# A change to a kernel

A Trainium2 kernel in Tile for eight cores. Each change is traced through the code before it is run; then its result is given, and at the end why.

## The inputs

From the reference program:

~~~python
kernel_name = 'mk_adaln_ffn_d2_seqx_r4_0bfec2'
~~~

The reference program's inputs, by name, type and shape, before any split over the cores:

~~~text
x: bfloat16 [64, 64, 1024]
cond_128: bfloat16 [64, 128]
fside_S_0: bfloat16 [64]
L0_cond_weight: bfloat16 [64, 16, 9]
L0_cond_c_weight: bfloat16 [64, 128]
L0_ffn_base_w: bfloat16 [1024, 1024]
L0_ffn_base_b: bfloat16 [1024]
L0_ffn_A: bfloat16 [64, 1024]
L0_ffn_B: bfloat16 [16, 1024, 64]
L0_ffn_router_w: bfloat16 [16, 1024]
L1_cond_W0: bfloat16 [128, 128]
L1_cond_b0: bfloat16 [128]
L1_cond_W1: bfloat16 [128, 128]
L1_cond_b1: bfloat16 [128]
L1_cond_W2: bfloat16 [128, 8]
L1_cond_b2: bfloat16 [8]
L1_cond_weight: bfloat16 [8, 64, 64, 1]
L1_cond_bias_k: bfloat16 [8, 64]
L1_ffn_base_W: bfloat16 [1024, 1024]
L1_ffn_gate_W: bfloat16 [28, 1024]
L1_ffn_lora_A: bfloat16 [28, 8, 1024]
L1_ffn_lora_B: bfloat16 [28, 1024, 8]
~~~

## The kernel

This version passes the check below.

~~~python
from concourse import bass, mybir
from concourse.libnrt import PhysicalAddress, get_dma_mask_from_physical, logical_to_physical_core_id
BF = mybir.dt.bfloat16
F32 = mybir.dt.float32
ALU = mybir.AluOpType
ACT = mybir.ActivationFunctionType
AX = mybir.AxisListType
CORES = ("core_a", "core_b", "hbm")
def input_shard_spec():
    return {
        "x": (CORES, None, None),
        "cond_128": (CORES, None),
        "L0_ffn_base_w": (CORES, None),
        "L0_ffn_A": (CORES, None),
        "L0_ffn_router_w": (CORES, None),
        "L0_ffn_B": (CORES, None, None),
        "L1_ffn_base_W": (CORES, None),
        "L1_ffn_gate_W": (None, CORES),
        "L1_ffn_lora_A": (None, None, CORES),
        "L1_ffn_lora_B": (None, CORES, None),
    }
def kernel(tc, ins, outs):
    nc = tc.nc
    out = outs[0]
    NT = 4
    with (
        nc.allow_low_precision("bf16 activations"),
        nc.allow_non_contiguous_dma("small strided loads"),
        tc.tile_pool(name="const", bufs=1) as cp,
        tc.tile_pool(name="work", bufs=2) as wp,
        tc.tile_pool(name="dr", bufs=2, space=bass.MemoryType.DRAM) as dp,
        tc.tile_pool(name="acc", bufs=4, space=bass.MemoryType.PSUM) as accp,
        tc.tile_pool(name="tp", bufs=2, space=bass.MemoryType.PSUM) as tpp,
        tc.tile_pool(name="sm", bufs=2, space=bass.MemoryType.PSUM) as smp,
    ):
        def acc():
            return accp.tile([128, 512], F32, tag="acc", name="acc")
        def tpb():
            return tpp.tile([128, 1024], BF, tag="tp", name="tpb")
        def sm():
            return smp.tile([128, 512], F32, tag="sm", name="smp")
        def accb():
            return accp.tile([128, 1024], BF, tag="acc", name="accb")
        def ct(shape, dt, name):
            return cp.tile(shape, dt, name=name, tag=name)
        xp = [ct([128, 1032], BF, f"xp{t}") for t in range(NT)]
        cw = ct([64, 144], BF, "cw")
        cwp = ct([64, 23, 16], BF, "cwp")
        nw = cp.tile([128, 1024], BF, name="nw", tag="n2k", bufs=4)
        nar = cp.tile([10, 1024], BF, name="nar", tag="n2k", bufs=4)
        nB = cp.tile([128, 2, 512], BF, name="nB", tag="n2k", bufs=4)
        nW = cp.tile([128, 1024], BF, name="nW", tag="n2k", bufs=4)
        nla = ct([112, 2, 128], BF, "nla")
        ng_ = ct([28, 128], BF, "ng")
        nlb = ct([28, 1024], BF, "nlb")
        nlT = ct([128, 8, 28], BF, "nlT")
        cnat = ct([8, 128], BF, "cnat")
        ccw = ct([64, 128], BF, "ccw")
        fsb = ct([128, 64], BF, "fsb")
        w0 = ct([128, 128], BF, "w0")
        w1 = ct([128, 128], BF, "w1")
        w2 = ct([128, 8], BF, "w2")
        b0 = ct([128, 1], BF, "b0")
        b1 = ct([128, 1], BF, "b1")
        b2 = ct([8, 8], BF, "b2")
        bk = ct([8, 64], BF, "bk")
        wd = ct([128, 4, 64], BF, "wd")
        wd2 = ct([128, 4, 2, 64], BF, "wd2")
        bbb = ct([128, 1024], BF, "bbb")
        T = ct([128, 2, 8, 64], BF, "T")
        ident = ct([128, 128], BF, "ident")
        i64 = ct([128, 64], BF, "i64")
        m16 = ct([128, 16], BF, "m16")
        mg8 = ct([128, 8], BF, "mg8")
        sel = ct([8, 4, 2, 64], BF, "sel")
        Sx = [ct([128, 8, 130], BF, f"Sx{t}") for t in range(NT)]
        BD = ct([128, 4, 128], BF, "BD")
        wz = ct([128, 128], BF, "wz")
        dum = ct([1, 8], BF, "dum")
        W1 = ct([128, 8, 1104], BF, "W1")
        W2 = ct([128, 8, 1024], BF, "W2")
        W3 = ct([128, 8, 1532], BF, "W3")
        S1 = ct([128, 1104], BF, "S1")
        S2 = ct([128, 1024], BF, "S2")
        S3 = ct([128, 1532], BF, "S3")
        OG = [ct([128, 7, 1024], BF, f"OG{t}") for t in range(NT)]
        ots = [ct([128, 1024], BF, f"ot{t}") for t in range(NT)]
        st = {}
        E = mybir.EngineType
        with tc.collective(
            replica_groups=[list(range(8))],
            shared_outs=[W1[:], W2[:], W3[:], *[o[:] for o in OG]],
            sems=17,
        ) as cc, tc.manual_schedule(engines={E.PE, E.DVE, E.Activation, E.Pool, E.SP}):
            xf = ins["x"].rearrange("n c l -> (n c) l")
            la = ins["L1_ffn_lora_A"].rearrange("e r d -> (e r) d")
            def ldx(eng, t):
                eng.dma_start(out=xp[t][:, 4:1028], in_=xf[t * 128:(t + 1) * 128, :])
            nc.sync.dma_start(out=nw[:], in_=ins["L0_ffn_base_w"][:, :])
            nc.sync.dma_start(out=nar[0:8, :], in_=ins["L0_ffn_A"][:, :])
            ldx(nc.sync, 0)
            nc.sync.dma_start(out=nar[8:10, :], in_=ins["L0_ffn_router_w"][:, :])
            nc.sync.dma_start(out=cw[:], in_=ins["L0_cond_weight"].rearrange("o c k -> o (c k)"))
            ldx(nc.sync, 1)
            nc.sync.dma_start(out=w0[:], in_=ins["L1_cond_W0"][:, :])
            nc.sync.dma_start(out=b0[:], in_=ins["L1_cond_b0"][:].unsqueeze(1))
            ldx(nc.sync, 2)
            nc.sync.dma_start(
                out=nB[:], in_=ins["L0_ffn_B"].rearrange("e (p i) r -> p e (i r)", i=8))
            nc.sync.dma_start(out=w1[:], in_=ins["L1_cond_W1"][:, :])
            nc.sync.dma_start(out=b1[:], in_=ins["L1_cond_b1"][:].unsqueeze(1))
            ldx(nc.sync, 3)
            nc.gpsimd.memset(ident[:], 0.0)
            nc.gpsimd.affine_select(
                out=ident[:], in_=ident[:], compare_op=ALU.not_equal, fill=1.0, base=0,
                pattern=[[-1, 128]], channel_multiplier=1)
            nc.gpsimd.dma_start(out=cnat[:], in_=ins["cond_128"][:, :])
            nc.gpsimd.dma_start(out=ccw[:], in_=ins["L0_cond_c_weight"][:, :])
            nc.gpsimd.dma_start(out=fsb[:], in_=ins["fside_S_0"][:].partition_broadcast(128))
            nc.gpsimd.dma_start(out=w2[:], in_=ins["L1_cond_W2"][:, :])
            nc.gpsimd.dma_start(out=b2[:], in_=ins["L1_cond_b2"][:].partition_broadcast(8))
            nc.gpsimd.dma_start(out=bk[:], in_=ins["L1_cond_bias_k"][:, :])
            nc.vector.memset(wz[:], 0.0)
            nc.vector.memset(dum[:], 0.0)
            nc.vector.memset(cwp[:], 0.0)
            for t in range(NT):
                nc.vector.memset(xp[t][:, 0:4], 0.0)
                nc.vector.memset(xp[t][:, 1028:1032], 0.0)
            nc.vector.memset(BD[:], 0.0)
            nc.vector.tensor_tensor(out=i64[:], in0=ident[:, 0:64], in1=ident[:, 64:128], op=ALU.add)
            nc.vector.reduce_sum(out=m16[:], in_=ident[:].rearrange("p (g c) -> p c g", c=16), axis=AX.X)
            nc.vector.reduce_sum(out=mg8[:], in_=ident[:].rearrange("p (g c) -> p g c", c=16), axis=AX.X)
            nc.scalar.activation(out=dum[:], in_=dum[:], func=ACT.Gelu)
            nc.gpsimd.memset(sel[:], 1.0)
            nc.gpsimd.affine_select(
                out=sel[:], in_=sel[:], compare_op=ALU.is_equal, fill=0.0, base=0,
                pattern=[[-2, 4], [-1, 2], [0, 64]], channel_multiplier=1)
            nc.gpsimd.memset(S3[96:128, 1276:1532], 0.0)
            pz = sm()
            for i in range(26):
                nc.tensor.matmul(pz[:, 0:128], lhsT=wz[:], rhs=wz[:], start=True, stop=True)
            nwv = nw[:].rearrange("o (j p) -> o p j", p=8)
            narv = nar[:].rearrange("o (j p) -> o p j", p=8)
            S1v = S1[:].rearrange("j (p f) -> j p f", p=8)
            p1 = [accb(), accb()]
            for p in range(8):
                nc.tensor.transpose(p1[p // 4][:, p % 4 * 128:(p % 4 + 1) * 128], nwv[:, 7 - p, :], ident[:])
            p1b = tpb()
            for p in range(8):
                nc.tensor.transpose(p1b[:, p * 10:(p + 1) * 10], narv[:, 7 - p, :], ident[0:10, 0:10])
            nc.scalar.copy(out=S1v[:, 0:4, 0:128], in_=p1[0][:, 0:512].rearrange("j (p f) -> j p f", p=4))
            nc.vector.tensor_copy(out=S1v[:, 4:8, 0:128], in_=p1[1][:, 0:512].rearrange("j (p f) -> j p f", p=4))
            nc.vector.tensor_copy(out=S1v[:, :, 128:138], in_=p1b[:, 0:80].rearrange("j (p f) -> j p f", p=8))
            nc.vector.tensor_copy(out=cwp[:, 7:16, :], in_=cw[:].rearrange("o (c k) -> o k c", k=9))
            for h in range(2):
                lo, hi = h * 552, (h + 1) * 552
                inc = cc.remote_dma_broadcast_einops(
                    W1[:, :, lo:hi], S1[:, lo:hi], remote_sem=cc.sems[h], repeat="R p f -> S p R f")
                cc.wait_inc(cc.sems[h], inc, acquire=[W1[:, :, lo:hi]])
            nB2 = cp.tile([128, 8, 128], BF, name="nB2", tag="n2k", bufs=4)
            nc.gpsimd.tensor_copy(out=nB2[:].rearrange("p i (e r) -> p i e r", e=2),
                                  in_=nB[:].rearrange("p e (i r) -> p i e r", i=8))
            def toeplitz():
                pT = tpb()
                for u in range(16):
                    nc.tensor.transpose(
                        pT[:, u * 64:(u + 1) * 64], cwp[:, u:u + 8, :].rearrange("o u c -> o (u c)"), ident[0:64, 0:64])
                nc.vector.tensor_copy(out=T[:].rearrange("p b u o -> p (b u o)"), in_=pT[:])
            def late_loads():
                nc.gpsimd.dma_start(
                    out=wd[:], in_=ins["L1_cond_weight"].rearrange("(h k) o i u -> (k o) h (i u)", k=2))
                nc.gpsimd.dma_start(out=nW[:], in_=ins["L1_ffn_base_W"][:, :])
                nc.gpsimd.dma_start(out=nla[:], in_=la.rearrange("(q p) d -> p q d", q=2))
                nc.gpsimd.dma_start(out=ng_[:], in_=ins["L1_ffn_gate_W"][:, :])
                nc.gpsimd.dma_start(out=nlb[:], in_=ins["L1_ffn_lora_B"].rearrange("e o r -> e (o r)"))
                nc.gpsimd.dma_start(out=bbb[:], in_=ins["L0_ffn_base_b"][:].partition_broadcast(128))
            def shard2():
                p2 = accb()
                for i in range(8):
                    nc.tensor.transpose(p2[:, i * 128:(i + 1) * 128], nB2[:, i, :], ident[:])
                S2v = S2[:].rearrange("k (o i) -> k i o", i=8)
                p2v = p2[:].rearrange("k (i o) -> k i o", i=8)
                nc.scalar.mul(out=S2v, in_=p2v, mul=0.5)
                inc = cc.remote_dma_broadcast_einops(W2[:], S2[:], remote_sem=cc.sems[2], repeat="R p f -> S p R f")
                cc.wait_inc(cc.sems[2], inc, acquire=[W2[:]])
            def send_w3(k, lo, hi):
                inc = cc.remote_dma_broadcast_einops(
                    W3[:, :, lo:hi], S3[:, lo:hi], remote_sem=cc.sems[k], repeat="R p f -> S p R f")
                cc.wait_inc(cc.sems[k], inc, acquire=[W3[:, :, lo:hi]])
            def shard3a():
                p3 = tpb()
                for c in range(8):
                    nc.tensor.transpose(p3[:, c * 128:(c + 1) * 128], nW[:, c * 128:(c + 1) * 128], ident[:])
                nc.scalar.copy(out=S3[:, 0:1024], in_=p3[:])
                send_w3(3, 0, 1024)
            def shard3b():
                p3b = tpb()
                nlv = nlb[:].rearrange("e (o r) -> e r o", r=8)
                for r in range(8):
                    nc.tensor.transpose(p3b[:, 512 + r * 28:512 + (r + 1) * 28], nlv[:, r, :], ident[0:28, 0:28])
                for q in range(2):
                    nc.tensor.transpose(p3b[:, q * 112:(q + 1) * 112], nla[:, q, :], ident[0:112, 0:112])
                nc.tensor.transpose(p3b[:, 224:252], ng_[:], ident[0:28, 0:28])
                nc.vector.tensor_copy(out=nlT[:], in_=p3b[:, 512:736].rearrange("o (r e) -> o r e", r=8))
                nc.vector.tensor_copy(out=S3[:, 1024:1276], in_=p3b[:, 0:252])
            def shard3c():
                p3c = tpb()
                for q in range(2):
                    nc.tensor.transpose(
                        p3c[0:112, q * 128:(q + 1) * 128],
                        nlT[:, 4 * q:4 * q + 4, :].rearrange("o r e -> o (r e)"), ident[:])
                nc.vector.tensor_scalar_mul(out=S3[0:112, 1276:1532], in0=p3c[0:112, 0:256], scalar1=2.0)
                send_w3(4, 1024, 1532)
            cT = ct([128, 72], BF, "cT")
            ctxb = ct([128, 8, 64], F32, "ctxb")
            def ctx():
                pc = smp.tile([128, 1024], BF, tag="sm", name="pc")
                nc.tensor.transpose(pc[:, 0:8], cnat[:], ident[0:8, 0:8])
                nc.tensor.transpose(pc[:, 8:72], ccw[:], ident[0:64, 0:64])
                nc.vector.tensor_copy(out=cT[:], in_=pc[:, 0:72])
            def ctx2():
                px = acc()
                for n in range(8):
                    nc.tensor.matmul(px[:, n * 64:(n + 1) * 64], lhsT=cT[:, n:n + 1].broadcast_to([128, 128]), rhs=cT[:, 8:72], start=True, stop=True)
                nc.vector.tensor_tensor(
                    out=ctxb[:], in0=px[:].rearrange("p (n o) -> p n o", n=8),
                    in1=fsb[:].unsqueeze(1).broadcast_to([128, 8, 64]), op=ALU.add)
            def mlp(i):
                w, b = ((w0, b0), (w1, b1))[i]
                h = cT[:, 0:8] if i == 0 else st["h"]
                ph = sm()
                nc.tensor.matmul(ph[:, 0:8], lhsT=w[:], rhs=h, start=True, stop=True)
                hT_ = ct([128, 8], BF, f"hmlp{i}")
                nc.scalar.activation(out=hT_[:], in_=ph[:, 0:8], func=ACT.Gelu, bias=b[:])
                st["h"] = hT_[:]
            def att_l():
                pa = sm()
                nc.tensor.matmul(pa[0:8, 0:8], lhsT=st["h"], rhs=w2[:], start=True, stop=True)
                al = ct([8, 8], F32, "al")
                nc.vector.tensor_tensor(out=al[:], in0=pa[0:8, 0:8], in1=b2[:], op=ALU.add)
                am = ct([8, 1], F32, "am")
                nc.vector.reduce_max(out=am[:], in_=al[:], axis=AX.X)
                nc.vector.tensor_scalar_mul(out=am[:], in0=am[:], scalar1=-1.0)
                ae = ct([8, 8], F32, "ae")
                asum = ct([8, 1], F32, "asum")
                nc.scalar.activation(out=ae[:], in_=al[:], func=ACT.Exp, bias=am[:], accum_out=asum[:])
                st["ae"] = ae, asum
            def att_s():
                ae, asum = st["ae"]
                nc.vector.reciprocal(out=asum[:], in_=asum[:])
                att = ct([8, 8], BF, "att")
                nc.vector.tensor_scalar_mul(out=att[:], in0=ae[:], scalar1=asum[:])
                st["att"] = att
            aggb = ct([128, 8, 64], F32, "aggb")
            attT = ct([8, 8], BF, "attT")
            D = ct([128, 4, 8, 64], BF, "D")
            def att_t():
                pt = tpb()
                nc.tensor.transpose(pt[0:8, 0:8], st["att"][:], ident[0:8, 0:8])
                nc.vector.tensor_copy(out=attT[:], in_=pt[0:8, 0:8])
            def att_b():
                ps = sm()
                for c in range(4):
                    nc.tensor.matmul(ps[:, c * 8:(c + 1) * 8], lhsT=sel[:, c, :, :].rearrange("k h o -> k (h o)"),
                                     rhs=attT[:], start=True, stop=True)
                pb = acc()
                for n in range(8):
                    nc.tensor.matmul(pb[:, n * 64:(n + 1) * 64], lhsT=attT[:, n:n + 1].broadcast_to([8, 128]), rhs=bk[:], start=True, stop=True)
                attb = ct([128, 4, 8], BF, "attb")
                nc.vector.tensor_copy(out=attb[:], in_=ps[:, 0:32].rearrange("p (c n) -> p c n", c=4))
                nc.scalar.copy(out=aggb[:], in_=pb[:].rearrange("p (n o) -> p n o", n=8))
                st["attb"] = attb
            def mix_d(c):
                nc.gpsimd.tensor_tensor(
                    out=D[:, c, :, :], in0=i64[:].unsqueeze(1).broadcast_to([128, 8, 64]),
                    in1=st["attb"][:, c, :].unsqueeze(2).broadcast_to([128, 8, 64]), op=ALU.mult)
            def mix_w():
                pg = acc()
                for c in range(4):
                    nc.tensor.matmul(pg[:], lhsT=wd2[:, c, :, :].rearrange("p d i -> p (d i)"),
                                     rhs=D[:, c, :, :].rearrange("p n o -> p (n o)"), start=(c == 0), stop=(c == 3))
                pgv = pg[:].rearrange("p (t n o) -> p t n o", t=4, n=2)
                nc.vector.tensor_copy(out=BD[0:64, :, 0:64], in_=pgv[0:64, :, 0, :])
                nc.scalar.copy(out=BD[64:128, :, 64:128], in_=pgv[64:128, :, 1, :])
            xb = [xp[t][:, 4:1028] for t in range(NT)]
            def bias_x(t):
                nc.gpsimd.tensor_tensor(out=xb[t], in0=xb[t], in1=bbb[:], op=ALU.add)
            def copy(fast, dst, src):
                if fast:
                    nc.vector.tensor_copy(out=dst, in_=src)
                else:
                    nc.scalar.copy(out=dst, in_=src)
            hT = [ct([128, 8, 128], BF, f"hT{t}") for t in range(NT)]
            def conv_a(t):
                pq = accb()
                for q in range(8):
                    nc.tensor.transpose(pq[:, q * 128:(q + 1) * 128], xp[t][:, q:q + 1024:8], ident[:])
                xT = wp.tile([128, 8, 8, 16], BF, tag="xT", name="xT")
                pv = pq[:].rearrange("j (q n c) -> j q n c", q=8, n=8)
                xv = xT[:].rearrange("j n q c -> j q n c")
                ed = wp.tile([128, 8, 16], BF, tag="ed", name="ed")
                nc.vector.tensor_tensor(
                    out=ed[:], in0=xp[t][:, 1024:1032].unsqueeze(2).broadcast_to([128, 8, 16]),
                    in1=m16[:].unsqueeze(1).broadcast_to([128, 8, 16]), op=ALU.mult)
                copy(t == 0, xv, pv)
                st["xT", t] = xT
                st["ed", t] = ed
            def conv_b(t):
                xT = st["xT", t]
                pq2 = tpb()
                for n in range(8):
                    nc.tensor.transpose(
                        pq2[:, n * 128:(n + 1) * 128], xT[:, n, :, :].rearrange("j q c -> j (q c)"), ident[:])
                pe = sm()
                nc.tensor.matmul(pe[:, 0:8], lhsT=st["ed", t][:].rearrange("p q c -> p (q c)"), rhs=mg8[:],
                                 start=True, stop=True)
                pv2 = pq2[:].rearrange("p (n j) -> p n j", n=8)
                copy(t < 2, Sx[t][:, :, 0:128], pv2)
                nc.vector.tensor_copy(out=Sx[t][:, :, 128:129], in_=pe[:, 0:8].unsqueeze(2))
            def conv_mm(t):
                for n in range(2):
                    po = acc()
                    for g in range(4):
                        for b in range(2):
                            nc.tensor.matmul(
                                po[:, g * 128:(g + 1) * 128].rearrange("j (p o) -> j p o", p=8),
                                lhsT=Sx[t][:, 4 * n + g, b:b + 128],
                                rhs=T[:, b, :, 16 * g:16 * g + 16], start=(b == 0), stop=(b == 1))
                    nc.vector.tensor_tensor(
                        out=hT[t][:, :, n * 64:(n + 1) * 64].rearrange("j p (g o) -> j g p o", g=4),
                        in0=po[:].rearrange("j (g p o) -> j g p o", g=4, p=8),
                        in1=ctxb[:, 2 * t + n, :].rearrange("j (g o) -> j g o", g=4).unsqueeze(2)
                        .broadcast_to([128, 4, 8, 16]),
                        op=ALU.add)
            W1v = W1[:].rearrange("j r (p f) -> j r p f", p=8)
            x1 = [cp.tile([128, 1024], BF, name=f"x1{t}", tag="n2k", bufs=4) for t in range(NT)]
            yT = [ct([128, 8, 128], BF, f"yT{t}") for t in range(3)]
            def topk_gate(lg, n, eps, out):
                m8 = wp.tile([128, 8], F32, tag="m8", name="m8")
                nc.vector.max(out=m8[:], in_=lg)
                nm = wp.tile([128, 1], F32, tag="nm", name="nm")
                nc.vector.tensor_scalar_mul(out=nm[:], in0=m8[:, 0:1], scalar1=-1.0)
                E = wp.tile([128, n], F32, tag=f"E{n}", name="E")
                Z = wp.tile([128, 1], F32, tag="Z", name="Z")
                Ev = E[:].rearrange("p (a b) -> p a b", b=lg.shape[2]) if len(lg.shape) == 3 else E[:]
                nc.scalar.activation(out=Ev, in_=lg, func=ACT.Exp, bias=nm[:], accum_out=Z[:])
                s = wp.tile([128, 1], F32, tag="s", name="s")
                nc.vector.scalar_tensor_tensor(
                    out=out, in0=lg, scalar=m8[:, 1:2], in1=Ev, op0=ALU.is_ge, op1=ALU.mult, accum_out=s[:])
                if eps:
                    nc.vector.scalar_tensor_tensor(
                        out=s[:], in0=Z[:], scalar=eps, in1=s[:], op0=ALU.mult, op1=ALU.add)
                r = wp.tile([128, 1], F32, tag="r", name="r")
                nc.vector.reciprocal(out=r[:], in_=s[:])
                return r
            def logits0(t):
                ps0 = sm()
                pv = ps0[:, 0:80].rearrange("p (r f) -> p r f", r=8)
                for p in range(8):
                    nc.tensor.matmul(pv, lhsT=hT[t][:, p, :], rhs=W1v[:, :, p, 128:138],
                                     start=(p == 0), stop=(p == 7))
                hid = pv[:, :, 0:8]
                if t < 2:
                    Em = wp.tile([128, 16], F32, tag="Em16", name="Em")
                    r = topk_gate(pv[:, :, 8:10], 16, 1e-6, Em[:].rearrange("p (a b) -> p a b", b=2))
                    hs = wp.tile([128, 64], BF, tag="hs", name="hs")
                    nc.vector.tensor_scalar_mul(
                        out=hs[:].rearrange("p (a b) -> p a b", a=8), in0=hid, scalar1=r[:])
                    P = wp.tile([128, 16, 64], BF, tag="P", name="P", bufs=1)
                    nc.vector.tensor_tensor(
                        out=P[:], in0=hs[:].unsqueeze(1).broadcast_to([128, 16, 64]),
                        in1=Em[:].unsqueeze(2).broadcast_to([128, 16, 64]), op=ALU.mult)
                    st["P", t] = P
                else:
                    hE = wp.tile([128, 144], BF, tag="hE", name="hE")
                    r = topk_gate(pv[:, :, 8:10], 16, 1e-6, hE[:, 128:144].rearrange("p (b a) -> p a b", b=2))
                    for d in range(2):
                        nc.vector.tensor_scalar_mul(
                            out=hE[:, 64 * d:64 * d + 64].rearrange("p (a b) -> p a b", a=8), in0=hid, scalar1=r[:])
                    st["hE", t] = hE
            def spread_p(t):
                hE = st["hE", t]
                pp = tpb()
                nc.tensor.transpose(pp[0:16, 128:256], hE[:, 128:144], ident[:])
                nc.tensor.transpose(pp[:, 0:128], hE[:, 0:128], ident[:])
                eT = wp.tile([16, 128], BF, tag="eT", name="eT")
                nc.vector.tensor_copy(out=eT[:], in_=pp[0:16, 128:256])
                h2 = wp.tile([128, 128], BF, tag="h2", name="h2")
                nc.scalar.copy(out=h2[:], in_=pp[:, 0:128])
                eD = dp.tile([16, 128], BF, tag="eD", name="eD")
                nc.sync.dma_start(out=eD[:], in_=eT[:])
                cb = cp.tile([128, 8, 128], BF, tag="S2" if t == 2 else "S1", name="cb")
                ea = eD[:]
                src = bass.AP(ea.tensor, ea.offset, [[1024, 2], [0, 64], [1, 1024]])
                nc.sync.dma_start(out=cb[:].rearrange("p c m -> p (c m)"), in_=src)
                st["cb", t] = cb, h2
            def mul_p(t):
                cb, h2 = st["cb", t]
                PT = wp.tile([128, 8, 128], BF, tag="PT", name="PT")
                nc.vector.tensor_tensor(
                    out=PT[:], in0=cb[:], in1=h2[:].unsqueeze(1).broadcast_to([128, 8, 128]), op=ALU.mult)
                st["PT", t] = PT
            def base0(t, h, ps):
                if (t, h) not in st:
                    st[t, h] = acc()
                av = st[t, h][:].rearrange("p (r f) -> p r f", r=4)
                for p in ps:
                    nc.tensor.matmul(av, lhsT=hT[t][:, p, :], rhs=W1v[:, 4 * h:4 * h + 4, p, 0:128],
                                     start=(p == 0), stop=False)
            def tr_p(t):
                P = st["P", t]
                pp = tpb()
                for c in range(8):
                    nc.tensor.transpose(pp[:, c * 128:(c + 1) * 128],
                                        P[:, 2 * c:2 * c + 2, :].rearrange("p e r -> p (e r)"), ident[:])
                PT = wp.tile([128, 8, 128], BF, tag="PT", name="PT")
                ppv = pp[:].rearrange("p (c m) -> p c m", c=8)
                nc.scalar.copy(out=PT[:], in_=ppv)
                st["PT", t] = PT
            def delta0(t, h):
                PT, a = st["PT", t], st[t, h]
                for c in range(8):
                    nc.tensor.matmul(a[:], lhsT=PT[:, c, :], rhs=W2[:, c, h * 512:(h + 1) * 512],
                                     start=False, stop=(c == 7))
                nc.vector.tensor_tensor(out=x1[t][:, h * 512:(h + 1) * 512], in0=a[:],
                                        in1=xb[t][:, h * 512:(h + 1) * 512], op=ALU.add)
            def cond1(t):
                y = yT[t % 3]
                for h in range(2):
                    py = acc()
                    for c in range(4):
                        d = 4 * h + c
                        nc.tensor.matmul(py[:, c * 128:(c + 1) * 128], lhsT=x1[t][:, d * 128:(d + 1) * 128],
                                         rhs=BD[:, t, :], start=True, stop=True)
                    nc.vector.tensor_tensor(
                        out=y[:, 4 * h:4 * h + 4, :], in0=py[:].rearrange("p (c m) -> p c m", c=4),
                        in1=aggb[:, 2 * t:2 * t + 2, :].rearrange("p n o -> p (n o)").unsqueeze(1)
                        .broadcast_to([128, 4, 128]), op=ALU.add)
            def logits1(t):
                y = yT[t % 3]
                ps1 = sm()
                for c in range(8):
                    nc.tensor.matmul(ps1[:, 0:252], lhsT=y[:, c, :], rhs=W3[:, c, 1024:1276],
                                     start=(c == 0), stop=(c == 7))
                Em = wp.tile([128, 28], F32, tag="Em28", name="Em")
                r = topk_gate(ps1[:, 224:252], 28, 0.0, Em[:])
                H = wp.tile([128, 8, 28], BF, tag="H", name="H")
                nc.vector.scalar_tensor_tensor(
                    out=H[:], in0=ps1[:, 0:224].rearrange("p (e r) -> p r e", e=28), scalar=r[:],
                    in1=Em[:].unsqueeze(1).broadcast_to([128, 8, 28]), op0=ALU.mult, op1=ALU.mult)
                st["H", t] = H
            def base1(t, i, w, cs=range(8)):
                n = w // 128
                if ("o", t, i) not in st:
                    st["o", t, i] = acc()
                a = st["o", t, i]
                y = yT[t % 3]
                av = a[:, 0:w].rearrange("p (r f) -> p r f", r=n)
                for c in cs:
                    nc.tensor.matmul(av, lhsT=y[:, c, :], rhs=W3[:, n * i:n * i + n, c * 128:(c + 1) * 128],
                                     start=(c == 0), stop=False)
            def tr_h(t):
                H = st["H", t]
                pp = tpb()
                for q in range(2):
                    nc.tensor.transpose(pp[0:112, q * 128:(q + 1) * 128],
                                        H[:, 4 * q:4 * q + 4, :].rearrange("p r e -> p (r e)"), ident[:])
                HT = wp.tile([112, 2, 128], BF, tag="HT", name="HT")
                nc.scalar.copy(out=HT[:], in_=pp[0:112, 0:256].rearrange("p (q m) -> p q m", q=2))
                st["HT", t] = HT
            def lora1(t, i, w):
                n = w // 128
                a, HT = st["o", t, i], st["HT", t]
                av = a[:, 0:w].rearrange("p (r f) -> p r f", r=n)
                for q in range(2):
                    nc.tensor.matmul(
                        av, lhsT=HT[:, q, :], rhs=W3[0:112, n * i:n * i + n, 1276 + q * 128:1276 + (q + 1) * 128],
                        start=False, stop=(q == 1))
                nc.vector.tensor_tensor(out=ots[t][:, w * i:w * i + w], in0=a[:, 0:w],
                                        in1=x1[t][:, w * i:w * i + w], op=ALU.add)
            def out1(t, i, w):
                base1(t, i, w)
                lora1(t, i, w)
            conv_a(0)
            ctx()
            toeplitz()
            conv_a(1)
            ctx2()
            conv_b(0)
            conv_a(2)
            conv_b(1)
            mlp(0)
            shard2()
            late_loads()
            conv_mm(0)
            conv_a(3)
            mlp(1)
            conv_mm(1)
            conv_b(2)
            conv_b(3)
            att_l()
            conv_mm(2)
            att_s()
            conv_mm(3)
            base0(0, 0, range(4))
            att_t()
            base0(0, 1, range(4))
            att_b()
            logits0(0)
            base0(0, 0, range(4, 8))
            base0(0, 1, range(4, 8))
            nc.gpsimd.tensor_copy(out=wd2[:], in_=wd[:].unsqueeze(2).broadcast_to([128, 4, 2, 64]))
            bias_x(0)
            mix_d(0)
            mix_d(1)
            logits0(1)
            base0(1, 0, range(8))
            tr_p(0)
            shard3a()
            base0(1, 1, range(8))
            shard3b()
            for t in (1, 2, 3):
                bias_x(t)
                if t < 3:
                    mix_d(t + 1)
            delta0(0, 0)
            shard3c()
            tr_p(1)
            delta0(0, 1)
            logits0(2)
            delta0(1, 0)
            mix_w()
            delta0(1, 1)
            cond1(0)
            spread_p(2)
            base0(2, 0, range(8))
            cond1(1)
            base0(2, 1, range(8))
            mul_p(2)
            logits1(0)
            delta0(2, 0)
            delta0(2, 1)
            tr_h(0)
            logits0(3)
            logits1(1)
            cond1(2)
            out1(0, 0, 512)
            spread_p(3)
            out1(0, 1, 512)
            base0(3, 0, range(8))
            logits1(2)
            base0(3, 1, range(4))
            tr_h(1)
            base0(3, 1, range(4, 8))
            out1(1, 0, 512)
            mul_p(3)
            out1(1, 1, 512)
            tr_h(2)
            out1(2, 0, 256)
            delta0(3, 0)
            delta0(3, 1)
            base1(2, 1, 256)
            cond1(3)
            lora1(2, 1, 256)
            base1(2, 2, 256, range(4))
            logits1(3)
            base1(2, 2, 256, range(4, 8))
            lora1(2, 2, 256)
            out1(2, 3, 256)
            base1(3, 0, 256)
            tr_h(3)
            base1(3, 1, 256, range(4))
            lora1(3, 0, 256)
            base1(3, 1, 256, range(4, 8))
            lora1(3, 1, 256)
            out1(3, 2, 256)
            out1(3, 3, 256)
            pieces = [(t, 512 * h, 512) for t in range(2) for h in range(2)]
            pieces += [(t, 256 * i, 256) for t in (2, 3) for i in range(4)]
            pieces = [(t, lo, w, cc.sems[5 + k]) for k, (t, lo, w) in enumerate(pieces)]
            ov = out.rearrange("(r t n) c l -> r t (n c) l", r=8, t=NT)
            ovr = out.rearrange("(r t n) c l -> t (n c) r l", r=8, t=NT)
            def phys(arm, rank):
                return logical_to_physical_core_id(arm.logical - arm.logical % 8 + rank, arm.node_id_4)
            for arm in tc.SwitchCoreId([mybir.EngineType.Pool, mybir.EngineType.SP], n=256):
                rank = arm.logical % 8
                root = phys(arm, 0)
                if rank:
                    pa = PhysicalAddress.from_phys(root, node_id=arm.node_id_4)
                    for t, lo, w, sem in pieces:
                        cc.remote_dma(
                            OG[t][:, rank - 1, lo:lo + w], ots[t][:, lo:lo + w], remote_sem=sem,
                            pid=pa.pnc, routing_id=pa.rid,
                            dma_engine_mask=get_dma_mask_from_physical(arm.pa.phys, root))
                else:
                    inc = sum(bin(get_dma_mask_from_physical(phys(arm, r), root)).count("1") for r in range(1, 8))
                    for t, lo, w, sem in pieces:
                        nc.sync.dma_start(out=ov[0, t][:, lo:lo + w], in_=ots[t][:, lo:lo + w])
                        cc.wait_inc(sem, inc, acquire=[OG[t][:, :, lo:lo + w]])
                        nc.sync.dma_start(out=ovr[t][:, 1:8, lo:lo + w], in_=OG[t][:, :, lo:lo + w])
~~~

## The check

Each version is built for the chip and then run in the instruction-level simulator with its race detector on. The run must end, and the outputs must be finite and agree with the reference within bounds. A version can fail by a data race, a semaphore race, a deadlock, NaN or inf, wrong values, a read of memory that it has not written, or a refusal by the build. The simulator fills memory that was never written with NaN and refuses most reads of bytes that still belong to an earlier tile. Tile gives a tile its slot at its first write; tiles of one tag take their slots in the order in which the code first writes them, while other ready work may be reordered; a deadlock over slots is found when the kernel is built. The race detector takes semaphore waits and drains, with what follows from them, as order. Queue order serves between TensorE's matmuls and transposes, except in the row-tile case below; on another engine it does not order a compute instruction's write after an earlier compute instruction's read, whatever the distance. It also counts as data races, when nothing orders them, two engines on one PSUM bank and 32-partition quadrant, reads included; two matmuls from different row tiles of one tiling mode into one bank and quadrant; and two Pool instructions in which different Q7 cores both read or both write the same 16 partitions, the cores being counted from each operand's start partition. A wait on an engine's compute instruction covers its earlier compute instructions. Most reads of SBUF or PSUM bytes last written under another tensor's name are refused, padding included.

## Change 1, to the kernel above

~~~diff
--- before.py
+++ after.py
@@ -52,8 +52,7 @@
         nW = cp.tile([128, 1024], BF, name="nW", tag="n2k", bufs=4)
         nla = ct([112, 2, 128], BF, "nla")
         ng_ = ct([28, 128], BF, "ng")
-        nlb = ct([28, 1024], BF, "nlb")
-        nlT = ct([128, 8, 28], BF, "nlT")
+        nlb = ct([128, 28, 8], BF, "nlb")
         cnat = ct([8, 128], BF, "cnat")
         ccw = ct([64, 128], BF, "ccw")
         fsb = ct([128, 64], BF, "fsb")
@@ -84,7 +83,9 @@
         S2 = ct([128, 1024], BF, "S2")
         S3 = ct([128, 1532], BF, "S3")
         OG = [ct([128, 7, 1024], BF, f"OG{t}") for t in range(NT)]
-        ots = [ct([128, 1024], BF, f"ot{t}") for t in range(NT)]
+        xc = {t: cp.tile([128, 1032], BF, name=f"xc{t}", tag=f"ot{t - 2}") for t in (2, 3)}
+        xq = {t: cp.tile([128, 8, 130], BF, name=f"xq{t}", tag=f"ot{t}") for t in (2, 3)}
+        xD = {t: dp.tile([8, 128, 130], BF, name=f"xD{t}", tag="xD") for t in (2, 3)}
         st = {}
         E = mybir.EngineType
         with tc.collective(
@@ -102,14 +103,12 @@
             nc.sync.dma_start(out=nar[8:10, :], in_=ins["L0_ffn_router_w"][:, :])
             nc.sync.dma_start(out=cw[:], in_=ins["L0_cond_weight"].rearrange("o c k -> o (c k)"))
             ldx(nc.sync, 1)
+            nc.sync.dma_start(
+                out=nB[:], in_=ins["L0_ffn_B"].rearrange("e (p i) r -> p e (i r)", i=8))
             nc.sync.dma_start(out=w0[:], in_=ins["L1_cond_W0"][:, :])
             nc.sync.dma_start(out=b0[:], in_=ins["L1_cond_b0"][:].unsqueeze(1))
-            ldx(nc.sync, 2)
-            nc.sync.dma_start(
-                out=nB[:], in_=ins["L0_ffn_B"].rearrange("e (p i) r -> p e (i r)", i=8))
             nc.sync.dma_start(out=w1[:], in_=ins["L1_cond_W1"][:, :])
             nc.sync.dma_start(out=b1[:], in_=ins["L1_cond_b1"][:].unsqueeze(1))
-            ldx(nc.sync, 3)
             nc.gpsimd.memset(ident[:], 0.0)
             nc.gpsimd.affine_select(
                 out=ident[:], in_=ident[:], compare_op=ALU.not_equal, fill=1.0, base=0,
@@ -117,25 +116,17 @@
             nc.gpsimd.dma_start(out=cnat[:], in_=ins["cond_128"][:, :])
             nc.gpsimd.dma_start(out=ccw[:], in_=ins["L0_cond_c_weight"][:, :])
             nc.gpsimd.dma_start(out=fsb[:], in_=ins["fside_S_0"][:].partition_broadcast(128))
-            nc.gpsimd.dma_start(out=w2[:], in_=ins["L1_cond_W2"][:, :])
-            nc.gpsimd.dma_start(out=b2[:], in_=ins["L1_cond_b2"][:].partition_broadcast(8))
-            nc.gpsimd.dma_start(out=bk[:], in_=ins["L1_cond_bias_k"][:, :])
             nc.vector.memset(wz[:], 0.0)
             nc.vector.memset(dum[:], 0.0)
             nc.vector.memset(cwp[:], 0.0)
-            for t in range(NT):
-                nc.vector.memset(xp[t][:, 0:4], 0.0)
-                nc.vector.memset(xp[t][:, 1028:1032], 0.0)
+            for z in (xp[0], xp[1], xc[2], xc[3]):
+                nc.vector.memset(z[:, 0:4], 0.0)
+                nc.vector.memset(z[:, 1028:1032], 0.0)
             nc.vector.memset(BD[:], 0.0)
             nc.vector.tensor_tensor(out=i64[:], in0=ident[:, 0:64], in1=ident[:, 64:128], op=ALU.add)
             nc.vector.reduce_sum(out=m16[:], in_=ident[:].rearrange("p (g c) -> p c g", c=16), axis=AX.X)
             nc.vector.reduce_sum(out=mg8[:], in_=ident[:].rearrange("p (g c) -> p g c", c=16), axis=AX.X)
             nc.scalar.activation(out=dum[:], in_=dum[:], func=ACT.Gelu)
-            nc.gpsimd.memset(sel[:], 1.0)
-            nc.gpsimd.affine_select(
-                out=sel[:], in_=sel[:], compare_op=ALU.is_equal, fill=0.0, base=0,
-                pattern=[[-2, 4], [-1, 2], [0, 64]], channel_multiplier=1)
-            nc.gpsimd.memset(S3[96:128, 1276:1532], 0.0)
             pz = sm()
             for i in range(26):
                 nc.tensor.matmul(pz[:, 0:128], lhsT=wz[:], rhs=wz[:], start=True, stop=True)
@@ -157,6 +148,17 @@
                 inc = cc.remote_dma_broadcast_einops(
                     W1[:, :, lo:hi], S1[:, lo:hi], remote_sem=cc.sems[h], repeat="R p f -> S p R f")
                 cc.wait_inc(cc.sems[h], inc, acquire=[W1[:, :, lo:hi]])
+            xg = ins["x"].rearrange("n (g c) l -> c (n g) l", g=4)
+            for t in (2, 3):
+                nc.gpsimd.dma_start(out=xc[t][:, 4:1028], in_=xg[:, 8 * t:8 * t + 8, :])
+            nc.gpsimd.dma_start(out=w2[:], in_=ins["L1_cond_W2"][:, :])
+            nc.gpsimd.dma_start(out=b2[:], in_=ins["L1_cond_b2"][:].partition_broadcast(8))
+            nc.gpsimd.dma_start(out=bk[:], in_=ins["L1_cond_bias_k"][:, :])
+            nc.gpsimd.memset(sel[:], 1.0)
+            nc.gpsimd.affine_select(
+                out=sel[:], in_=sel[:], compare_op=ALU.is_equal, fill=0.0, base=0,
+                pattern=[[-2, 4], [-1, 2], [0, 64]], channel_multiplier=1)
+            nc.gpsimd.memset(S3[96:128, 1276:1532], 0.0)
             nB2 = cp.tile([128, 8, 128], BF, name="nB2", tag="n2k", bufs=4)
             nc.gpsimd.tensor_copy(out=nB2[:].rearrange("p i (e r) -> p i e r", e=2),
                                   in_=nB[:].rearrange("p e (i r) -> p i e r", i=8))
@@ -167,13 +169,24 @@
                         pT[:, u * 64:(u + 1) * 64], cwp[:, u:u + 8, :].rearrange("o u c -> o (u c)"), ident[0:64, 0:64])
                 nc.vector.tensor_copy(out=T[:].rearrange("p b u o -> p (b u o)"), in_=pT[:])
             def late_loads():
+                nc.gpsimd.dma_start(out=bbb[:], in_=ins["L0_ffn_base_b"][:].partition_broadcast(128))
                 nc.gpsimd.dma_start(
                     out=wd[:], in_=ins["L1_cond_weight"].rearrange("(h k) o i u -> (k o) h (i u)", k=2))
                 nc.gpsimd.dma_start(out=nW[:], in_=ins["L1_ffn_base_W"][:, :])
+                for t in (2, 3):
+                    nc.gpsimd.tensor_copy(
+                        out=xq[t][:, :, 0:129], in_=xc[t][:].rearrange("p (j q) -> p q j", q=8))
+                    nc.sync.dma_start(out=xD[t][:].rearrange("q p j -> p q j"), in_=xq[t][:])
                 nc.gpsimd.dma_start(out=nla[:], in_=la.rearrange("(q p) d -> p q d", q=2))
                 nc.gpsimd.dma_start(out=ng_[:], in_=ins["L1_ffn_gate_W"][:, :])
-                nc.gpsimd.dma_start(out=nlb[:], in_=ins["L1_ffn_lora_B"].rearrange("e o r -> e (o r)"))
-                nc.gpsimd.dma_start(out=bbb[:], in_=ins["L0_ffn_base_b"][:].partition_broadcast(128))
+                nc.gpsimd.dma_start(out=nlb[:], in_=ins["L1_ffn_lora_B"].rearrange("e o r -> o e r"))
+                for t in (2, 3):
+                    xd = xD[t][:]
+                    nc.sync.dma_start(
+                        out=Sx[t][:].rearrange("p e j -> p (e j)"),
+                        in_=bass.AP(xd.tensor, xd.offset, [[1040, 128], [1, 1040]]))
+                ldx(nc.sync, 2)
+                ldx(nc.sync, 3)
             def shard2():
                 p2 = accb()
                 for i in range(8):
@@ -195,21 +208,15 @@
                 send_w3(3, 0, 1024)
             def shard3b():
                 p3b = tpb()
-                nlv = nlb[:].rearrange("e (o r) -> e r o", r=8)
-                for r in range(8):
-                    nc.tensor.transpose(p3b[:, 512 + r * 28:512 + (r + 1) * 28], nlv[:, r, :], ident[0:28, 0:28])
+                nlv = nlb[:].rearrange("o e r -> o (e r)")
                 for q in range(2):
                     nc.tensor.transpose(p3b[:, q * 112:(q + 1) * 112], nla[:, q, :], ident[0:112, 0:112])
                 nc.tensor.transpose(p3b[:, 224:252], ng_[:], ident[0:28, 0:28])
-                nc.vector.tensor_copy(out=nlT[:], in_=p3b[:, 512:736].rearrange("o (r e) -> o r e", r=8))
-                nc.vector.tensor_copy(out=S3[:, 1024:1276], in_=p3b[:, 0:252])
-            def shard3c():
-                p3c = tpb()
                 for q in range(2):
                     nc.tensor.transpose(
-                        p3c[0:112, q * 128:(q + 1) * 128],
-                        nlT[:, 4 * q:4 * q + 4, :].rearrange("o r e -> o (r e)"), ident[:])
-                nc.vector.tensor_scalar_mul(out=S3[0:112, 1276:1532], in0=p3c[0:112, 0:256], scalar1=2.0)
+                        p3b[0:112, 256 + q * 128:256 + (q + 1) * 128], nlv[:, q * 112:(q + 1) * 112], ident[:])
+                nc.vector.tensor_copy(out=S3[:, 1024:1276], in_=p3b[:, 0:252])
+                nc.vector.tensor_scalar_mul(out=S3[0:112, 1276:1532], in0=p3b[0:112, 256:512], scalar1=2.0)
                 send_w3(4, 1024, 1532)
             cT = ct([128, 72], BF, "cT")
             ctxb = ct([128, 8, 64], F32, "ctxb")
@@ -335,6 +342,7 @@
             W1v = W1[:].rearrange("j r (p f) -> j r p f", p=8)
             x1 = [cp.tile([128, 1024], BF, name=f"x1{t}", tag="n2k", bufs=4) for t in range(NT)]
             yT = [ct([128, 8, 128], BF, f"yT{t}") for t in range(3)]
+            ots = [cp.tile([128, 1024], BF, name=f"ot{t}", tag=f"ot{t}") for t in range(NT)]
             def topk_gate(lg, n, eps, out):
                 m8 = wp.tile([128, 8], F32, tag="m8", name="m8")
                 nc.vector.max(out=m8[:], in_=lg)
@@ -444,10 +452,10 @@
                                      start=(c == 0), stop=(c == 7))
                 Em = wp.tile([128, 28], F32, tag="Em28", name="Em")
                 r = topk_gate(ps1[:, 224:252], 28, 0.0, Em[:])
-                H = wp.tile([128, 8, 28], BF, tag="H", name="H")
+                H = wp.tile([128, 28, 8], BF, tag="H", name="H")
                 nc.vector.scalar_tensor_tensor(
-                    out=H[:], in0=ps1[:, 0:224].rearrange("p (e r) -> p r e", e=28), scalar=r[:],
-                    in1=Em[:].unsqueeze(1).broadcast_to([128, 8, 28]), op0=ALU.mult, op1=ALU.mult)
+                    out=H[:], in0=ps1[:, 0:224].rearrange("p (e r) -> p e r", e=28), scalar=r[:],
+                    in1=Em[:].unsqueeze(2).broadcast_to([128, 28, 8]), op0=ALU.mult, op1=ALU.mult)
                 st["H", t] = H
             def base1(t, i, w, cs=range(8)):
                 n = w // 128
@@ -464,7 +472,7 @@
                 pp = tpb()
                 for q in range(2):
                     nc.tensor.transpose(pp[0:112, q * 128:(q + 1) * 128],
-                                        H[:, 4 * q:4 * q + 4, :].rearrange("p r e -> p (r e)"), ident[:])
+                                        H[:, 14 * q:14 * q + 14, :].rearrange("p e r -> p (e r)"), ident[:])
                 HT = wp.tile([112, 2, 128], BF, tag="HT", name="HT")
                 nc.scalar.copy(out=HT[:], in_=pp[0:112, 0:256].rearrange("p (q m) -> p q m", q=2))
                 st["HT", t] = HT
@@ -487,52 +495,48 @@
             conv_a(1)
             ctx2()
             conv_b(0)
-            conv_a(2)
-            conv_b(1)
             mlp(0)
             shard2()
             late_loads()
+            conv_b(1)
             conv_mm(0)
-            conv_a(3)
             mlp(1)
             conv_mm(1)
-            conv_b(2)
-            conv_b(3)
             att_l()
-            conv_mm(2)
+            base0(0, 0, range(4))
             att_s()
-            conv_mm(3)
-            base0(0, 0, range(4))
+            base0(0, 1, range(4))
             att_t()
-            base0(0, 1, range(4))
+            base0(1, 0, range(4))
             att_b()
             logits0(0)
             base0(0, 0, range(4, 8))
             base0(0, 1, range(4, 8))
+            logits0(1)
             nc.gpsimd.tensor_copy(out=wd2[:], in_=wd[:].unsqueeze(2).broadcast_to([128, 4, 2, 64]))
             bias_x(0)
             mix_d(0)
             mix_d(1)
-            logits0(1)
-            base0(1, 0, range(8))
+            base0(1, 0, range(4, 8))
             tr_p(0)
-            shard3a()
             base0(1, 1, range(8))
-            shard3b()
             for t in (1, 2, 3):
                 bias_x(t)
                 if t < 3:
                     mix_d(t + 1)
             delta0(0, 0)
-            shard3c()
+            shard3a()
             tr_p(1)
             delta0(0, 1)
+            shard3b()
+            conv_mm(2)
+            delta0(1, 0)
             logits0(2)
-            delta0(1, 0)
+            delta0(1, 1)
+            conv_mm(3)
             mix_w()
-            delta0(1, 1)
+            spread_p(2)
             cond1(0)
-            spread_p(2)
             base0(2, 0, range(8))
             cond1(1)
             base0(2, 1, range(8))
~~~

### Trace

1. The hunks, in order.
 - `nlb` becomes [128,28,8] and `nlT` is dropped.
 - `ots` moves down and keeps tags ot0..ot3. New `xc[2]`, `xc[3]` take tags ot0, ot1; `xq[2]`, `xq[3]` [128,8,130] take ot2, ot3; `xD` [8,128,130] is in DRAM, tag xD, bufs=2.
 - SP loads: `nB` is earlier, `ldx` 2 and 3 leave the head.
 - Pool loads of `w2`, `b2`, `bk`, the `sel` work and the S3 memset move behind the W1 sends. The edge memsets cover xp[0], xp[1], xc[2], xc[3].
 - Two Pool DMAs fill `xc`.
 - `late_loads` gains the Pool copies xc to xq, the SP DMAs xq to xD and xD to Sx, then `ldx` 2 and 3.
 - shard3b absorbs shard3c in one tpb bank, with e-major lora order. `H` and `tr_h` follow that order.
 - The schedule drops conv_a/conv_b for t=2,3 and reorders conv_mm, base0, logits0, shard3 and spread_p.

2. `nlb`: is "e o r -> o e r" the right shape? The old tile was 28 by (o r)=1024 with r=8, so o=128, and the new load fills [128,28,8]. In shard3b, `nlv[:, q*112:(q+1)*112]` is [128,112] and its transpose is [112,128], at p3b columns 256..383 and 384..511. `nla` fills 0..223 and `ng_` 224..251. All lie in one 2 KiB bank and counts are even; transposes overwrite and do not accumulate. The DVE reads, 0:252 and rows 0:112 of 256:512, touch only written elements. The gap 252:256 is not read.

3. Does the hidden order agree? `la` rows are (e r), so row q*112+k holds expert 14q+k//8 and r=k%8. The new S3 columns 1276.. carry the same index in their partitions. `H` is now [128,28,8] with `Em` broadcast on the last dim, and `tr_h` takes 14q..14q+13. ps1 columns 0:224 are e-major. The contraction pairs index with index; this closes.

4. Tags ot0..ot3: xc[2] and xc[3] are written first and last read by the Pool copies; `ots[0]` is first written in lora1(0,..), much later. xq[2] and xq[3] are last read by the SP DMAs. No cycle. Every output piece of `ots` is written before its DMA. Growth per slot is 32 bytes, while `nlb` and `nlT` give back about 2 KB, so space closes.

5. Geometry of `xg`: x is 8 by 64 by 1024 per core. "c (n g) l" has g stride 16*1024 and n stride 64*1024 = 4 times that, so (n g) is one stride. Slice 8t..8t+8 has 8 rows: n=2t, 2t+1 and g=0..3. The source [16,8,1024] walks xc partition p=8c+(4n+g). The differing ranks have equal counts, as with `cb` from [2,64,1024]. The edges 0:4 and 1028:1032 are memset, so all 1032 columns of xc are written.

6. The copy is `out=xq[t][:, :, 0:129], in_=xc[t][:].rearrange("p (j q) -> p q j", q=8)`. 1032/8=129, so xq[p,q,j]=xc[p,8j+q] for j=0..128. First j=0, q=0 reads column 0; last j=128, q=7 reads column 1031. In bounds, and both operands are SBUF, legal for Pool.

7. Does the DRAM round trip land right? xD is q,p,j with strides 16640,130,1. The readback [[1040,128],[1,1040]] gives Sx partition 16q+p//8 = 16q+c, inner p%8 = 4n+g, then j. The old conv_b produced partition (q c) and the same inner index, with column 128 from `xp` columns 1024..1031. Middle case q=3, c=5, p=43: flat 49920+5590=55510, divided by 1040 gives partition 53 = 16*3+5, remainder 390 = 3*130. Correct. The raw AP uses `xd.tensor`, as the `eD` readback does; the tile access history can order the two DMAs by completion semaphore.

8. Who writes every byte read by `nc.sync.dma_start(out=xD[t][:].rearrange("q p j -> p q j"), in_=xq[t][:])`? Its source is all of [128,8,130], j=0..129. Step 6 is the only writer of xq and stops at j=128. Element j=129 of each q is written by nothing: 8 elements per partition, 1024 per tile. Could an earlier tile have written them? xq[2] and xq[3] are the first tiles in ot2 and ot3, and no memset covers xq; the loop over z lists xp[0], xp[1], xc[2], xc[3]. The DMA therefore reads never-written SBUF on every schedule.

9. Are those bytes consumed later? conv_mm uses `Sx[t][:, 4*n+g, b:b+128]` with b=0,1, so the last column is 128. The fill value does not reach a matmul. The arithmetic would stay right, but the DMA read of xq, then the xD readback, still read bytes without a value. In the kernel S3 rows 112:128 of 1276:1532 are likewise never used by lora1 (it reads W3[0:112]), and yet the memset covers them before the send. Here no such write covers column 129.

10. Edges of xp[2], xp[3] lose their memset. The remaining reads are `xb[t]`, columns 4:1028, filled by `ldx`. conv_a(2) and conv_a(3) are gone. This closes.

11. Acc slots: base0(0,0), base0(0,1), base0(1,0) hold three and pb in att_b takes the fourth. pb is read by ACT, then base0(1,1) takes its slot. delta0(0,0) and delta0(0,1) free two, which conv_mm(2) uses. No over-subscription.

12. Tag P, bufs=1: logits0(1) on DVE waits for tr_p(0). PE reaches tr_p(0) after base0(1,0,4:8), which needs only hT[1] and W1, and its tpb slot was freed by earlier copies. No cycle.

13. n2k: written in the order nw, nar, nB, nB2, nW, x1[0..3]. x1[3] can take the slot of nW, read by shard3a well before delta0(3,0). SP's wait in late_loads hangs on Pool's xc load and copy. `cb` at tag S2 comes after the S2 send. The moved S3 memset and the DVE write to rows 96:112 are ordered as tracked accesses to one tile.

14. Weighing: layout, slots, banks and schedule close. The one fault is step 8, certain on every schedule: the DMA from `xq[t][:]` reads column 129, never written. It is met in late_loads, long before any output. The doubt is that a plain copy of unused fill might be tolerated, since nothing computes on it. The forecast is a refused read of unwritten memory.

Verdict before the run: it reads memory that it has not written, or goes out of bounds (chance of passing: 23 in 100).

### Result

The version read memory that it had not written, or went out of bounds.

~~~text
concourse.bass_interp.WorkerFailure: Worker process crashed during simulation: 1 (exit code 1), 2 (exit code 1), 3 (exit code 1), 4 (exit code 1), 5 (exit code 1), 7 (exit code 1), 8 (exit code 1)
Worker 1 raised RuntimeError: Attempt to read data for sbuf tensor xq2_162 (id: 57) accessed memory that's partially uninitialized
(The other workers' errors are in this exception's `raised`, and on stderr.)
~~~

## Trying a fix

Step 8 found it. The sbuf tensor `xq2_162` is `xq[2]`; `partially uninitialized` fits its column 129, unwritten beside the copied 0:129. `xq[3]` has the same gap. A repair must write column 129 before each DMA: narrowing that DMA would leave holes in `xD` for the 1040-element readback.

~~~diff
--- before.py
+++ after.py
@@ -175,4 +175,5 @@
                 nc.gpsimd.dma_start(out=nW[:], in_=ins["L1_ffn_base_W"][:, :])
                 for t in (2, 3):
+                    nc.gpsimd.memset(xq[t][:, :, 129:130], 0.0)
                     nc.gpsimd.tensor_copy(
                         out=xq[t][:, :, 0:129], in_=xc[t][:].rearrange("p (j q) -> p q j", q=8))
~~~

The memset writes j=129 and the copy writes j=0..128, so all 1040 elements per partition have values before the SP DMA, and `xD` and `Sx` are then full too. Both Pool writes start at partition 0, so the Q7 cores split them alike, and no space is added. The remaining risk is a fault hidden behind the first: the untested readback order, the slot reuse by `ots`, or the new lora order. Steps 3, 4 and 7 hold on a recount, which favours a pass. Chance of passing: 83 in 100.

The patched version passed the check.

The pass confirms that column 129 of `xq` was the one fault the check met; it was not run on a chip. The patch cures it: the DMA's source is now written in full, at the price of a small Pool write per tile. "A repair must write column 129" is too strong: narrowing both the store and the readback to 129 columns would also leave no unwritten byte read.

## Why change 1 failed

The rule that decides the case is the check's own, confirmed by the message: the SBUF source of a `dma_start` may hold no unwritten bytes, padding included. Before the change there was no `xq`, and no DMA touched `Sx`: `conv_b` wrote columns 0:129 of `Sx[t]`, and `conv_mm` read no further.

By the code only the checker objects. On a chip the DMA would carry leftover bytes into column 129 of `Sx`, which nothing reads; not run. The patch gives those bytes a value, but no output depends on it.

The trace in hindsight. Step 8 decided it, and step 9 showed that nothing computes on the unwritten elements.

The failing run settles the doubt in step 14: a plain copy of unused fill is not tolerated. The pass of the patched version supports the closings on layout, slots and schedule in the simulator; it carries the same round trip through `xD`.

To carry over. When a change stages data through a padded tile, compare what the writes cover together with what each read takes, a DMA's source included, padding and all, even if nothing computes on the padding.
